# A change to a kernel

A Trainium2 kernel in Tile for eight cores. Each change is traced through the code before it is run; then its result is given, and at the end why.

## The inputs

From the reference program:

~~~python
kernel_name = 'mk_conv_attn_hybrid_d2_conv_nchw256_r2_dcbaa4'
~~~

The reference program's inputs, by name, type and shape, before any split over the cores:

~~~text
x: bfloat16 [4, 128, 32, 32]
L0_conv_Wq: bfloat16 [16, 128]
L0_conv_bq: bfloat16 [16]
L0_conv_Wk: bfloat16 [16, 128]
L0_conv_bk: bfloat16 [16]
L0_conv_Wv: bfloat16 [128, 128]
L0_conv_bv: bfloat16 [128]
L0_conv_gamma: bfloat16 [1]
L1_attn_qkv_w: bfloat16 [128, 2048]
L1_attn_qkv_b: bfloat16 [2048]
L1_attn_lunchbox: bfloat16 [128, 32]
L1_attn_proj_w: bfloat16 [1024, 128]
L1_attn_proj_b: bfloat16 [128]
L1_ffn_router_w: bfloat16 [8, 128]
L1_ffn_w1: bfloat16 [8, 341, 128]
L1_ffn_w2: bfloat16 [8, 128, 341]
L1_ffn_w3: bfloat16 [8, 341, 128]
~~~

## The kernel

This version passes the check below.

~~~python
import concourse.bass as bass
import concourse.tile as tile
from concourse import mybir
from concourse.masks import make_identity
from concourse.replica_groups import get_cc_xor_peer_info
BF = mybir.dt.bfloat16
F32 = mybir.dt.float32
AF = mybir.ActivationFunctionType
OP = mybir.AluOpType
AX = mybir.AxisListType
ET = mybir.EngineType
NE = 8
NH = 341
OFF = (0, 128, 213)
CUT = (0, 256, 384, 512)
OUT = ((0,), (1, 2))
def input_shard_spec():
    return {"x": (("core_a", "core_b"), None, None, None)}
def _popcount(info):
    return bin(info.peer_dma_mask).count("1")
def kernel(tc, ins, outs):
    nc = tc.nc
    out = outs[0][:, :, :, :]
    ins = {k: a[tuple(slice(None) for _ in a.shape)] for k, a in ins.items()}
    with (
        tc.sbuf_pool(name="const", bufs=1) as cp,
        tc.sbuf_pool(name="work", bufs=4) as wp,
        tc.manual_schedule(),
    ):
        _body(tc, nc, ins, out, cp, wp)
def _body(tc, nc, ins, out, cp, wp):
    def sb(name, shape, dt=BF):
        return cp.tile(shape, dt, name=name)
    def route(arm, to_rank):
        return get_cc_xor_peer_info(arm.logical, (arm.logical % 8) ^ to_rank, node_id_4=arm.node_id_4)
    def flat(a):
        return a.rearrange("p a b -> p (a b)")
    ps1 = tc.psum_pool(name="ps1", bufs=1)
    pp = ps1.__enter__()
    S = [pp.tile([128, 2, 512], F32, name=f"S{k}") for k in range(3)]
    K = [pp.tile([128, 512], F32, name=f"K{k}") for k in range(2)]
    KB = [k[:].bitcast(BF) for k in K]
    SB = [flat(k[:]).bitcast(BF) for k in S]
    xs = sb("xs", [128, 2, 512])
    ident = sb("ident", [128, 128])
    perm = sb("perm", [128, 128])
    wqk = sb("wqk", [16, 2, 128])
    bqc = sb("bqc", [16, 1])
    wv = sb("wv", [128, 128])
    gam = sb("gam", [128, 1])
    bvr = sb("bvr", [1, 128])
    pbr = sb("pbr", [1, 128])
    pbb = sb("pbb", [128, 128])
    tpb = sb("tpb", [128, 2, 128], F32)
    qkvw = sb("qkvw", [128, 2, 512])
    brow = sb("brow", [8, 128])
    lb = sb("lb", [128, 32])
    pw = sb("pw", [128, 8, 128])
    rw = sb("rw", [8, 128])
    w1t = sb("w1t", [128, 2656])
    w3t = sb("w3t", [128, 2656])
    wtl = sb("wtl", [128, 2, 128])
    wtt = sb("wtt", [128, 2, 128])
    w2t = sb("w2t", [128, 3, 1024])
    ones = sb("ones", [1, 128])
    junk = sb("junk", [128, 512])
    eps5 = sb("eps5", [128, 1], F32)
    permf = sb("permf", [128, 128], F32)
    xin = ins["x"][0].rearrange("c h w -> c (h w)")
    nc.sync.dma_start(out=wqk[:, 1, :], in_=ins["L0_conv_Wk"])
    for arm in tc.SwitchCoreId([ET.SP], n=128):
        s = arm.logical % 2
        nc.sync.dma_start(out=xs[:, 0, :], in_=xin[:, 512 * s:512 * (s + 1)])
        nc.sync.dma_start(out=xs[:, 1, :], in_=xin[:, 512 * (1 - s):512 * (2 - s)])
    nc.sync.dma_start(out=wv[:], in_=ins["L0_conv_Wv"])
    nc.scalar.dma_start(out=wqk[:, 0, :], in_=ins["L0_conv_Wq"])
    nc.scalar.preload_act_table_set("natural_log_exp_and_others")
    nc.scalar.dma_start(out=rw[:], in_=ins["L1_ffn_router_w"])
    nc.scalar.dma_start(out=lb[:], in_=ins["L1_attn_lunchbox"])
    nc.vector.memset(junk[:], 0.0)
    nc.vector.memset(ones[:], 1.0)
    nc.vector.memset(eps5[:], 1e-5)
    lno = [sb(f"lno{k}", [128, 258]) for k in range(2)]
    for k in range(2):
        nc.vector.memset(lno[k][:, 256:258], 0.0)
    make_identity(nc, ident[:])
    nc.gpsimd.dma_start(out=bqc[:], in_=ins["L0_conv_bq"].unsqueeze(1))
    nc.gpsimd.dma_start(out=gam[:], in_=ins["L0_conv_gamma"].unsqueeze(0).to_broadcast([128, 1]))
    nc.gpsimd.dma_start(out=bvr[:], in_=ins["L0_conv_bv"].unsqueeze(0))
    nc.gpsimd.dma_start(out=pbr[:], in_=ins["L1_attn_proj_b"].unsqueeze(0))
    for arm in tc.SwitchCoreId([ET.Pool], n=128):
        s = arm.logical % 2
        for qv in range(2):
            lo = 1024 * qv + 512 * s
            nc.gpsimd.dma_start(out=qkvw[:, qv, :], in_=ins["L1_attn_qkv_w"][:, lo:lo + 512])
            nc.gpsimd.dma_start(
                out=brow[4 * qv:4 * qv + 4, :],
                in_=ins["L1_attn_qkv_b"][lo:lo + 512].rearrange("(h d) -> h d", h=4),
            )
        for hf in range(2):
            nc.gpsimd.tensor_copy(
                out=perm[:, 64 * hf:64 * hf + 64], in_=ident[:, 64 * (hf ^ s):64 * (hf ^ s) + 64]
            )
    nc.gpsimd.tensor_copy(out=permf[:], in_=perm[:])
    w1f = ins["L1_ffn_w1"].rearrange("e h c -> (e h) c")
    w3f = ins["L1_ffn_w3"].rearrange("e h c -> (e h) c")
    w2f = ins["L1_ffn_w2"].rearrange("e c h -> (e c) h")
    for j in range(3):
        nc.sync.dma_start_transpose(out=w2t[:, j, :], in_=w2f[:, OFF[j]:OFF[j] + 128])
    nc.sync.dma_start_transpose(out=w1t[:], in_=w1f[0:2656, :])
    nc.sync.dma_start_transpose(out=w3t[:], in_=w3f[0:2656, :])
    nc.sync.dma_start(out=pw[:], in_=ins["L1_attn_proj_w"].rearrange("(j d) c -> d j c", j=8))
    nc.sync.dma_start(out=wtl[:, 0, :], in_=w1f[2600:2728, :])
    nc.sync.dma_start(out=wtl[:, 1, :], in_=w3f[2600:2728, :])
    nc.sync.dma_start(out=pbb[:], in_=ins["L1_attn_proj_b"].unsqueeze(0).to_broadcast([128, 128]))
    lnp = [sb(f"lnp{k}", [128, 258]) for k in range(2)]
    NP = len(CUT) - 1
    ya = [sb(f"ya{g}", [128, 8, CUT[o[-1] + 1] - CUT[o[0]]]) for g, o in enumerate(OUT)]
    yo = [sb(f"yo{g}", [128, CUT[o[-1] + 1] - CUT[o[0]]]) for g, o in enumerate(OUT)]
    ccx = tc.collective(
        replica_groups=[list(range(8))], shared_outs=[lnp[0][:], lnp[1][:]] + [y[:] for y in ya], sems=2 + NP
    )
    cc = ccx.__enter__()
    def warm(n, ps, cols=128):
        for _ in range(n):
            nc.tensor.matmul(ps[:, 0:cols], junk[:, 0:128], junk[:, 0:cols], start=True, stop=True)
    a_sb = sb("a_sb", [128, 128])
    b_sb = sb("b_sb", [128, 1], F32)
    u = sb("u", [128, 512])
    wvt = sb("wvt", [128, 128])
    vt = sb("vt", [128, 8, 128])
    gamf = sb("gamf", [128, 1], F32)
    xres = sb("xres", [128, 512])
    warm(5, S[1][:, 1, :], 512)
    warm(1, S[1][:, 1, :])
    nc.tensor.matmul(S[2][:, 0, 0:128], wqk[:, 0, :], wqk[:, 1, :], start=True, stop=True)
    nc.tensor.matmul(S[2][:, 0, 128:129], wqk[:, 1, :], bqc[:], start=True, stop=True)
    nc.vector.tensor_scalar(out=a_sb[:], in0=S[2][:, 0, 0:128], scalar1=0.25, scalar2=None, op0=OP.mult)
    nc.vector.tensor_scalar(out=b_sb[:], in0=S[2][:, 0, 128:129], scalar1=0.25, scalar2=None, op0=OP.mult)
    warm(4, S[1][:, 1, :])
    nc.tensor.matmul(S[1][:, 0, 0:128], a_sb[:], xs[:, 0, 0:128], start=True, stop=True)
    nc.tensor.matmul(S[2][:, 0, 0:384], a_sb[:], xs[:, 0, 128:512], start=True, stop=True)
    nc.tensor.transpose(KB[1][:, 0:128], wv[:], ident[:])
    nc.vector.tensor_scalar(out=u[:, 0:128], in0=S[1][:, 0, 0:128], scalar1=b_sb[:], scalar2=None, op0=OP.add)
    nc.scalar.activation(out=u[:, 128:512], in_=S[2][:, 0, 0:384], func=AF.Identity, bias=b_sb[:])
    nc.vector.tensor_copy(out=wvt[:], in_=KB[1][:, 0:128])
    nc.vector.tensor_copy(out=gamf[:], in_=gam[:])
    rs = sb("rs", [128, 4], F32)
    nmax = sb("nmax", [128, 4], F32)
    rr = sb("rr", [128, 4], F32)
    t = sb("t", [128, 4, 128], F32)
    lnt = sb("lnt", [128, 4, 128])
    mv = sb("mv", [128, 4, 2], F32)
    st = sb("st", [128, 4, 6], F32)
    lv = sb("lv", [128, 4], F32)
    rstd = sb("rstd", [128, 4], F32)
    mv2 = sb("mv2", [128, 4, 2], F32)
    st2 = sb("st2", [128, 4, 6], F32)
    lv2 = sb("lv2", [128, 4], F32)
    rstd2 = sb("rstd2", [128, 4], F32)
    p = [sb(f"p{i}", [128, 1024]) for i in range(4)]
    pt = [sb(f"pt{i}", [128, 8, 128]) for i in range(4)]
    nmr = sb("nmr", [128, 4], F32)
    def scores(i):
        for b in range(2):
            nc.tensor.matmul(S[i % 3][:, b, :], u[:, 128 * i:128 * i + 128], xs[:, b, :], start=True, stop=True)
    def rowmax(i):
        nc.vector.tensor_reduce(
            out=nmax[:, i:i + 1], in_=flat(S[i % 3][:]), axis=AX.X, op=OP.max, negate=True
        )
    def expo(i):
        nc.scalar.activation(
            out=p[i][:], in_=flat(S[i % 3][:]), func=AF.Exp, bias=nmax[:, i:i + 1], accum_out=rs[:, i:i + 1]
        )
    def values(half):
        nc.tensor.matmul(
            K[1 - half][:], ones[:], bvr[:].unsqueeze(1).to_broadcast([1, 4, 128]), start=True, stop=False,
            skip_group_check=True,
        )
        for m in range(4):
            nc.tensor.matmul(
                K[1 - half][:, 128 * m:128 * m + 128], xs[:, half, 128 * m:128 * m + 128], wvt[:], start=False,
                stop=m == 3, skip_group_check=True,
            )
    def values_out(half):
        nc.scalar.activation(
            out=flat(vt[:, 4 * half:4 * half + 4, :]), in_=K[1 - half][:], func=AF.Copy, scale=gamf[:]
        )
    def ptrans(i, m0, m1, ps):
        for m in range(m0, m1):
            nc.tensor.transpose(ps[:, 128 * (m - m0):128 * (m - m0) + 128], p[i][:, 128 * m:128 * m + 128], ident[:])
    def pcopy(i, m0, m1, ps, eng):
        eng(out=flat(pt[i][:, m0:m1, :]), in_=ps[:, 0:128 * (m1 - m0)])
    def o_slot(i):
        return K[i % 2][:, 0:128]
    def attend(i):
        for m in range(8):
            nc.tensor.matmul(o_slot(i), pt[i][:, m, :], vt[:, m, :], start=m == 0, stop=m == 7)
    def recip(i):
        nc.vector.reciprocal(out=rr[:, i:i + 1], in_=rs[:, i:i + 1])
    def t_out(i):
        nc.vector.scalar_tensor_tensor(
            out=t[:, i, :], in0=o_slot(i), scalar=rr[:, i:i + 1], in1=xres[:, 128 * i:128 * i + 128],
            op0=OP.mult, op1=OP.add,
        )
    def bn(src, i, st, mv):
        nc.vector.bn_stats(out=st[:, i, :], in_=src[:, i, :])
    def ag(i, st, mv):
        nc.vector.bn_aggr(out=mv[:, i, :], in_=st[:, i, :])
    def root(i, mv, lv, rstd, n=1):
        j = i + n
        nc.scalar.activation(out=lv[:, i:j], in_=mv[:, i:j, 1], func=AF.Ln, bias=eps5[:])
        nc.scalar.activation(out=rstd[:, i:j], in_=lv[:, i:j], func=AF.Exp, scale=-0.5)
    def norm(dst, src, i, mv, rstd):
        nc.vector.tensor_scalar(
            out=dst[:, i, :], in0=src[:, i, :], scalar1=mv[:, i, 0:1], scalar2=rstd[:, i:i + 1],
            op0=OP.subtract, op1=OP.mult,
        )
    def norm_act(dst, src, i, mv, rstd):
        nc.scalar.activation(
            out=dst[:, i, :], in_=src[:, i, :], func=AF.Identity, scale=rstd[:, i:i + 1], bias=nmr[:, i:i + 1]
        )
    def shift(i, mv, rstd, n=1):
        nc.vector.scalar_tensor_tensor(
            out=nmr[:, i:i + n], in0=mv[:, i:i + n, 0], scalar=-1.0, in1=rstd[:, i:i + n], op0=OP.mult, op1=OP.mult
        )
    def lntrans(k):
        for q in range(2):
            nc.tensor.transpose(BB[2 * k][:, 128 * q:128 * q + 128], lnt[:, 2 * k + q, :], ident[:])
    def lnout(k):
        with nc.allow_low_precision(reason="the sum is an operand of a bf16 matmul"):
            nc.scalar.activation(
                out=lno[k][:, 0:256], in_=BB[2 * k][:, 0:256], func=AF.Copy, accum_out=lno[k][:, 256:257]
            )
    scores(0)
    values(0)
    scores(1)
    values(1)
    scores(2)
    rowmax(0)
    values_out(0)
    expo(0)
    rowmax(1)
    values_out(1)
    expo(1)
    scores(3)
    rowmax(2)
    ptrans(0, 0, 8, KB[1])
    for i in range(4):
        nc.tensor.transpose(KB[0][:, 128 * i:128 * i + 128], xs[:, 0, 128 * i:128 * i + 128], ident[:])
    expo(2)
    rowmax(3)
    expo(3)
    nc.vector.tensor_copy(out=xres[:], in_=KB[0][:, 0:512])
    ptrans(1, 0, 8, SB[1])
    pcopy(0, 0, 8, KB[1], nc.vector.tensor_copy)
    pcopy(1, 0, 8, SB[1], nc.vector.tensor_copy)
    ptrans(2, 0, 4, SB[2])
    ptrans(2, 4, 8, SB[2][:, 1024:2048])
    attend(0)
    pcopy(2, 0, 4, SB[2], nc.vector.tensor_copy)
    pcopy(2, 4, 8, SB[2][:, 1024:2048], nc.scalar.copy)
    nc.vector.reciprocal(out=rr[:], in_=rs[:])
    t_out(0)
    attend(1)
    ptrans(3, 0, 4, SB[0])
    ptrans(3, 4, 8, SB[1])
    pcopy(3, 0, 4, SB[0], nc.scalar.copy)
    bn(t, 0, st, mv)
    t_out(1)
    pcopy(3, 4, 8, SB[1], nc.vector.tensor_copy)
    attend(2)
    attend(3)
    bn(t, 1, st, mv)
    ag(0, st, mv)
    t_out(2)
    ag(1, st, mv)
    root(0, mv, lv, rstd, 2)
    bn(t, 2, st, mv)
    t_out(3)
    ag(2, st, mv)
    root(2, mv, lv, rstd)
    bn(t, 3, st, mv)
    ag(3, st, mv)
    norm(lnt, t, 0, mv, rstd)
    norm(lnt, t, 1, mv, rstd)
    root(3, mv, lv, rstd)
    norm(lnt, t, 2, mv, rstd)
    norm(lnt, t, 3, mv, rstd)
    ps1.__exit__(None, None, None)
    ps2 = tc.psum_pool(name="ps2", bufs=1, reuse_waits="tile")
    pq = ps2.__enter__()
    B = [pq.tile([128, 512], F32, name=f"B{k}") for k in range(8)]
    BB = [k[:].bitcast(BF) for k in B]
    nc.tensor.matmul(B[4][:, 0:8], brow[:], ident[0:8, 0:8], start=True, stop=True)
    nc.tensor.matmul(B[4][:, 8:16], rw[:], ident[0:8, 0:8], start=True, stop=True)
    def m_slot(h):
        return B[(6, 7, 4, 5)[h]][:, 0:128]
    def mix_start(h):
        if h < 2:
            nc.tensor.matmul(m_slot(h), ones[:], pbr[:], start=True, stop=False)
            nc.tensor.matmul(m_slot(h), permf[:], t[:, h, :], start=False, stop=False)
        else:
            nc.tensor.matmul(m_slot(h), permf[:], tpb[:, h - 2, :], start=True, stop=False)
    mix_start(0)
    mix_start(1)
    for j in range(8):
        nc.tensor.matmul(B[4][:, 128:256], ident[:], pw[:, j, :], start=j == 0, stop=j == 7)
    lntrans(0)
    lnout(0)
    if True:
        def send():
            for arm in tc.SwitchCoreId([ET.Pool], n=128):
                r = route(arm, (arm.logical % 8) ^ 1)
                for k in range(2):
                    cc.remote_dma(
                        lnp[k][:], lno[k][:], remote_sem=cc.sems[k], pid=r.peer_pid,
                        routing_id=r.peer_routing_id, dma_engine_mask=r.peer_dma_mask,
                    )
        def receive(k):
            for arm in tc.SwitchCoreId([ET.Pool], n=128):
                r = route(arm, (arm.logical % 8) ^ 1)
                cc.wait_inc(cc.sems[k], _popcount(r), acquire=[lnp[k][:]])
        v = sb("v", [128, 4, 2, 2, 256])
        rwt = sb("rwt", [128, 8])
        bvh = sb("bvh", [128, 4], F32)
        lsum = sb("lsum", [128, 1], F32)
        lsc = sb("lsc", [128, 1], F32)
        bql = sb("bql", [128, 4], F32)
        g = sb("g", [128, 4], F32)
        bvg = sb("bvg", [128, 4])
        pws = sb("pws", [128, 128])
        def vbank(sl, k, b):
            return B[((1, 3), (0, 2), (1, 3), (0, 2))[2 * sl + k][b]]
        def vproj(sl, k, heads=range(4)):
            src = (lno, lnp)[sl][k]
            for h in heads:
                nc.tensor.matmul(
                    vbank(sl, k, h // 2)[:, 256 * (h % 2):256 * (h % 2) + 256], qkvw[:, 1, 128 * h:128 * h + 128],
                    src[:, 0:256], start=True, stop=True,
                )
        def vout(sl, k, b, eng):
            eng(
                out=v[:, 2 * b:2 * b + 2, sl, k, :],
                in_=vbank(sl, k, b)[:, 0:512].rearrange("p (h n) -> p h n", h=2),
            )
        def qproj(sl, k):
            for h in range(4):
                nc.tensor.matmul(
                    B[5][:, h:h + 1], qkvw[:, 0, 128 * h:128 * h + 128], (lno, lnp)[sl][k][:, 256:257],
                    start=sl + k + h == 0, stop=sl + k == 2, skip_group_check=True,
                )
        lntrans(1)
        lnout(1)
        for w in range(2):
            nc.tensor.transpose(BB[4][:, 512 + 128 * w:640 + 128 * w], wtl[:, w, :], ident[:])
        send()
        for i in range(2):
            nc.gpsimd.tensor_tensor(out=tpb[:, i, :], in0=t[:, 2 + i, :], in1=pbb[:], op=OP.add)
        vproj(0, 0)
        qproj(0, 0)
        vout(0, 0, 0, nc.scalar.copy)
        nc.vector.tensor_reduce(out=lsum[:], in_=lb[:], axis=AX.X, op=OP.add)
        nc.vector.tensor_copy(out=bvh[:], in_=B[4][:, 4:8])
        nc.vector.tensor_scalar(out=lsc[:], in0=lsum[:], scalar1=128.0 ** -0.5, scalar2=None, op0=OP.mult)
        nc.vector.tensor_copy(out=rwt[:], in_=B[4][:, 8:16])
        nc.vector.tensor_scalar(
            out=bql[:], in0=B[4][:, 0:4], scalar1=lsc[:], scalar2=1024.0, op0=OP.mult, op1=OP.mult
        )
        nc.vector.tensor_copy(out=pws[:], in_=B[4][:, 128:256])
        nc.vector.tensor_copy(out=flat(wtt[:]), in_=BB[4][:, 512:768])
        vout(0, 0, 1, nc.vector.tensor_copy)
        vproj(0, 1)
        qproj(0, 1)
        vout(0, 1, 0, nc.scalar.copy)
        vout(0, 1, 1, nc.vector.tensor_copy)
        receive(0)
        qproj(1, 0)
        vproj(1, 0, (0, 1))
        vout(1, 0, 0, nc.scalar.copy)
        receive(1)
        qproj(1, 1)
        vproj(1, 1, (0, 1))
        vproj(1, 0, (2, 3))
        vproj(1, 1, (2, 3))
        mix_start(2)
        nc.vector.scalar_tensor_tensor(
            out=g[:], in0=B[5][:, 0:4], scalar=lsc[:], in1=bql[:], op0=OP.mult, op1=OP.add
        )
        pg = [sb(f"pg{h}", [128, 8, 128]) for h in range(4)]
        def scale_proj(h, j0=0, j1=8):
            nc.vector.tensor_scalar(
                out=pg[h][:, j0:j1, :], in0=pw[:, j0:j1, :], scalar1=g[:, h:h + 1], scalar2=None, op0=OP.mult
            )
        nc.gpsimd.tensor_tensor(
            out=flat(pg[3][:]), in0=flat(pw[:]), in1=g[:, 3:4].to_broadcast([128, 1024]), op=OP.mult
        )
        nc.gpsimd.memset(w2t[0:43, 2, :], 0.0)
        scale_proj(0, 0, 4)
        scale_proj(0, 4, 8)
        nc.vector.tensor_tensor(out=bvg[:], in0=bvh[:], in1=g[:], op=OP.mult)
        vout(1, 1, 0, nc.scalar.copy)
        vout(1, 0, 1, nc.scalar.copy)
        scale_proj(1)
        scale_proj(2)
        vout(1, 1, 1, nc.scalar.copy)
        t2b = sb("t2b", [128, 4, 128])
        xn = sb("xn", [128, 4, 128])
        xt = sb("xt", [128, 2, 2, 256])
        def mix(h):
            vh = v[:, h].rearrange("d a b (p j) -> d (a b p) j", j=8)
            for j in range(8):
                nc.tensor.matmul(m_slot(h), vh[:, :, j], pg[h][:, j, :], start=False, stop=False)
            nc.tensor.matmul(
                m_slot(h), bvg[:, h:h + 1].to_broadcast([128, 128]), pws[:], start=False, stop=True
            )
        def stats(h):
            nc.vector.bn_stats(out=st2[:, h, :], in_=m_slot(h))
        def norm2(h):
            nc.vector.tensor_scalar(
                out=xn[:, h, :], in0=m_slot(h), scalar1=mv2[:, h, 0:1], scalar2=rstd2[:, h:h + 1],
                op0=OP.subtract, op1=OP.mult,
            )
        def plain(h):
            nc.scalar.copy(out=t2b[:, h, :], in_=m_slot(h))
        xp = (BB[0], BB[2])
        def xtrans(h):
            for kind, m in ((0, ident), (1, perm)):
                lo = 256 * kind + 128 * (h % 2)
                nc.tensor.transpose(xp[h // 2][:, lo:lo + 128], xn[:, h, :], m[:])
        mix_start(3)
        for h in range(4):
            mix(h)
        stats(0)
        ag(0, st2, mv2)
        root(0, mv2, lv2, rstd2)
        plain(0)
        stats(1)
        ag(1, st2, mv2)
        root(1, mv2, lv2, rstd2)
        plain(1)
        stats(2)
        norm2(0)
        ag(2, st2, mv2)
        root(2, mv2, lv2, rstd2)
        stats(3)
        ag(3, st2, mv2)
        root(3, mv2, lv2, rstd2)
        norm2(1)
        xtrans(0)
        warm(2, B[1], 512)
        norm2(2)
        xtrans(1)
        warm(1, B[1], 512)
        norm2(3)
        nc.scalar.preload_act_table_set("silu_and_others")
        plain(2)
        for kind in range(2):
            nc.vector.tensor_copy(out=xt[:, 0, kind, :], in_=xp[0][:, 256 * kind:256 * kind + 256])
        xtrans(2)
        xtrans(3)
        for kind in range(2):
            nc.vector.tensor_copy(out=xt[:, 1, kind, :], in_=xp[1][:, 256 * kind:256 * kind + 256])
        nc.vector.tensor_copy(out=t2b[:, 3, :], in_=m_slot(3))
        lg = B[3][:, 0:32].rearrange("p (i e) -> p i e", i=4)
        sg = sb("sg", [128, 24, 512])
        hh = sb("hh", [128, 24, 512])
        xe = [sb(f"xe{e}", [128, 512]) for e in range(NE)]
        def wchunk(wt, tail, c):
            e, j = divmod(c, 3)
            if e == NE - 1 and j == 2:
                return wtt[:, tail, :]
            return wt[:, e * NH + OFF[j]:e * NH + OFF[j] + 128]
        def up1_bank(c):
            return B[(0, 1, 2, 7, 3, 4, 0, 1, 2, 7, 3, 4)[c] if c < 12 else (2, 4)[c % 2]]
        def up1_half(c, k):
            nc.tensor.matmul(
                up1_bank(c)[:, 256 * k:256 * k + 256], wchunk(w1t, 0, c), xt[:, k, 1, :], start=True, stop=True
            )
        def up1(c, mm=True, act=True):
            b = up1_bank(c)
            if mm:
                nc.tensor.matmul(b[:, :], wchunk(w1t, 0, c), xt[:, :, 1, :], start=True, stop=True)
            if act:
                nc.scalar.activation(out=sg[:, c, :], in_=b[:, :], func=AF.Silu)
        HP = (4, 9, 14, 18)
        def up3(c):
            b = B[(5, 0, 1)[c % 3]]
            nc.tensor.matmul(b[:, :], wchunk(w3t, 1, c), xe[c // 3][:], start=True, stop=True)
            if c in HP:
                h3 = wp.tile([128, 512], BF, name="h3")
                nc.scalar.copy(out=h3[:, :], in_=b[:, :])
                nc.gpsimd.tensor_tensor(out=hh[:, c, :], in0=sg[:, c, :], in1=h3[:, :], op=OP.mult)
            else:
                nc.vector.tensor_tensor(out=hh[:, c, :], in0=sg[:, c, :], in1=b[:, :], op=OP.mult)
        def y_ps(a):
            return B[(7, 3, 6)[a]][:, 0:CUT[a + 1] - CUT[a]]
        def residual(a):
            n = CUT[a + 1] - CUT[a]
            for q in range(n // 128):
                nc.tensor.matmul(
                    y_ps(a)[:, 128 * q:128 * q + 128], t2b[:, CUT[a] // 128 + q, :], perm[:], start=q == 0,
                    stop=False, skip_group_check=True,
                )
        def down(c, a):
            e, j = divmod(c, 3)
            nc.tensor.matmul(
                y_ps(a), w2t[:, j, 128 * e:128 * e + 128], hh[:, c, CUT[a]:CUT[a + 1]],
                start=False, stop=c == 23, skip_group_check=True,
            )
        for k in range(2):
            for i in (2 * k, 2 * k + 1):
                nc.tensor.matmul(
                    lg[:, i, :], xt[:, k, 0, 128 * (i % 2):128 * (i % 2) + 128], rwt[:], start=True, stop=True
                )
            for c in range(2):
                up1_half(c, k)
        up1(0, mm=False)
        m8 = sb("m8", [128, 4, 8], F32)
        for i in range(4):
            nc.vector.max(out=m8[:, i, :], in_=lg[:, i, :])
        ld = sb("ld", [128, 4, 8], F32)
        nc.vector.tensor_tensor(out=ld[:], in0=lg, in1=m8[:, :, 0:1].to_broadcast([128, 4, 8]), op=OP.subtract)
        sel = sb("sel", [128, 4, 8], F32)
        nc.vector.tensor_tensor(out=sel[:], in0=lg, in1=m8[:, :, 1:2].to_broadcast([128, 4, 8]), op=OP.is_ge)
        th = sb("th", [128, 4, 8], F32)
        nc.scalar.activation(out=th[:], in_=ld[:], func=AF.Tanh, scale=0.5)
        up1(1, mm=False)
        up1(2)
        up1(3)
        for c in range(4, 10):
            up1(c, act=False)
        rc = sb("rc", [128, 4, 8], F32)
        se9 = sb("se9", [128, 4, 8], F32)
        nc.vector.tensor_scalar(out=se9[:], in0=sel[:], scalar1=1e-9, scalar2=None, op0=OP.add)
        nc.vector.tensor_scalar(out=rc[:], in0=th[:], scalar1=-1.0, scalar2=1.0, op0=OP.mult, op1=OP.add)
        nc.vector.reciprocal(out=rc[:], in_=rc[:])
        ws = sb("ws", [128, 4, 8], F32)
        qz = sb("qz", [128, 4, 8], F32)
        nc.vector.scalar_tensor_tensor(
            out=qz[:], in0=rc[:], scalar=0.5, in1=se9[:], op0=OP.subtract, op1=OP.mult
        )
        nc.vector.scalar_tensor_tensor(
            out=ws[:], in0=rc[:], scalar=0.5, in1=sel[:], op0=OP.subtract, op1=OP.mult
        )
        zd = sb("zd", [128, 4], F32)
        nc.vector.tensor_reduce(out=zd[:], in_=qz[:], axis=AX.X, op=OP.add)
        nc.vector.reciprocal(out=zd[:], in_=zd[:])
        gt = sb("gt", [128, 4, 8], F32)
        nc.vector.tensor_tensor(
            out=gt[:], in0=ws[:], in1=zd[:].unsqueeze(2).to_broadcast([128, 4, 8]), op=OP.mult
        )
        xg = [sb(f"xg{e}", [128, 4, 128]) for e in range(NE)]
        def gate(e, lo=0):
            nc.gpsimd.tensor_tensor(
                out=xg[e][:, lo:, :], in0=xn[:, lo:, :], in1=gt[:, lo:, e:e + 1].to_broadcast([128, 4 - lo, 128]),
                op=OP.mult,
            )
        def gated(e):
            ps = B[6][:].bitcast(BF)[:, 0:512]
            for q in range(4):
                nc.tensor.transpose(ps[:, 128 * q:128 * q + 128], xg[e][:, q, :], perm[:])
            nc.vector.tensor_copy(out=xe[e][:], in_=ps)
        gtb = sb("gtb", [128, 4, 8])
        nc.vector.tensor_copy(out=gtb[:], in_=gt[:])
        for i in range(3):
            nc.vector.tensor_scalar(
                out=xg[0][:, i, :], in0=xn[:, i, :], scalar1=gt[:, i, 0:1], scalar2=None, op0=OP.mult
            )
        gate(0, 3)
        gate(1)
        for i in range(4):
            nc.tensor.matmul(B[5][0:8, 128 * i:128 * i + 128], gtb[:, i, :], perm[:], start=True, stop=True)
        gT = sb("gT", [8, 512])
        up1(4, mm=False)
        up1(5, mm=False)
        nc.scalar.copy(out=gT[:], in_=B[5][0:8, :])
        for c in range(6, 10):
            up1(c, mm=False)
        gated(0)
        up1(10)
        up1(11)
        gb = [sb(f"gb{e}", [128, 512]) for e in range(NE)]
        for e in range(2, NE):
            nc.sync.dma_start(
                out=gb[e][:], in_=gT[e:e + 1, :].unsqueeze(1).to_broadcast([1, 128, 512])
            )
        def spread(e):
            nc.gpsimd.tensor_tensor(
                out=xe[e][:].rearrange("c (a n) -> c a n", a=2), in0=xt[:, :, 1, :],
                in1=gb[e][:].rearrange("c (a n) -> c a n", a=2), op=OP.mult,
            )
        spread(2)
        spread(3)
        LAG = 8
        EARLY = {3: ((0, 0),), 4: ((0, 1), (1, 0)), 5: ((1, 1), (2, 0)), 6: ((2, 1), (3, 0)), 7: ((3, 1),)}
        nb = 4
        n1 = 12
        for c in range(24 + LAG):
            if c < 24:
                up3(c)
                if c in HP:
                    for e in ((4, 5), (6, 7), (), ())[HP.index(c)]:
                        spread(e)
                if c == 0:
                    gated(c // 3 + 1)
                while n1 < 24 and n1 - 9 < (4 if c in (2, 3) else min(c, 6 + (c - 6) * 10 / 15)):
                    up1(n1)
                    n1 += 1
            for k, a in EARLY.get(c, ()):
                for b in OUT[a]:
                    if k == 0:
                        residual(b)
                    down(k, b)
            if c >= 4 + LAG:
                k = c - LAG
                down({18: 19, 19: 20, 20: 18}.get(k, k), 0)
            if c > 27:
                down(nb, 1)
                nb += 1
        for c in range(nb, 24):
            down(c, 1)
        for c in range(4, 24):
            down(c, 2)
        of = out.rearrange("b c h w -> c b (h w)").rearrange("c b (s n) -> c b s n", s=2)
        for g, pieces in enumerate(OUT):
            for a in pieces:
                lo = CUT[a] - CUT[pieces[0]]
                (nc.vector.tensor_copy if a == 2 else nc.scalar.copy)(
                    out=yo[g][:, lo:lo + CUT[a + 1] - CUT[a]], in_=y_ps(a)
                )
        for arm in tc.SwitchCoreId([ET.Pool, ET.SP], n=128):
            rank = arm.logical % 8
            for g, pieces in enumerate(OUT):
                lo, hi = CUT[pieces[0]], CUT[pieces[-1] + 1]
                if rank:
                    r = route(arm, 0)
                    for a in pieces:
                        cols = slice(CUT[a] - lo, CUT[a + 1] - lo)
                        cc.remote_dma(
                            ya[g][:, rank, cols], yo[g][:, cols], remote_sem=cc.sems[2 + a], pid=r.peer_pid,
                            routing_id=r.peer_routing_id, dma_engine_mask=r.peer_dma_mask,
                        )
                else:
                    total = sum(
                        _popcount(get_cc_xor_peer_info(arm.logical ^ q, q, node_id_4=arm.node_id_4))
                        for q in range(1, 8)
                    )
                    nc.sync.dma_start(out=of[:, 0, 0, lo:hi], in_=yo[g][:])
                    for a in pieces:
                        cc.wait_inc(cc.sems[2 + a], total, acquire=[ya[g][:]])
                    by = ya[g][:].rearrange("c (b s) n -> c b s n", s=2)
                    nc.sync.dma_start(out=of[:, :, 1, lo:hi], in_=by[:, :, 1, :])
                    nc.sync.dma_start(out=of[:, 1:4, 0, lo:hi], in_=by[:, 1:4, 0, :])
        ccx.__exit__(None, None, None)
        ps2.__exit__(None, None, None)
~~~

## The check

Each version is built for the chip and then run in the instruction-level simulator with its race detector on. The run must end, and the outputs must be finite and agree with the reference within bounds. A version can fail by a data race, a semaphore race, a deadlock, NaN or inf, wrong values, a read of memory that it has not written, or a refusal by the build. The simulator fills memory that was never written with NaN and refuses most reads of bytes that still belong to an earlier tile. Tile gives a tile its slot at its first write; tiles of one tag take their slots in the order in which the code first writes them, while other ready work may be reordered; a deadlock over slots is found when the kernel is built.

## Change 1, to the kernel above

~~~diff
--- before.py
+++ after.py
@@ -72,8 +72,8 @@
         s = arm.logical % 2
         nc.sync.dma_start(out=xs[:, 0, :], in_=xin[:, 512 * s:512 * (s + 1)])
         nc.sync.dma_start(out=xs[:, 1, :], in_=xin[:, 512 * (1 - s):512 * (2 - s)])
-    nc.sync.dma_start(out=wv[:], in_=ins["L0_conv_Wv"])
     nc.scalar.dma_start(out=wqk[:, 0, :], in_=ins["L0_conv_Wq"])
+    nc.scalar.dma_start(out=wv[:], in_=ins["L0_conv_Wv"])
     nc.scalar.preload_act_table_set("natural_log_exp_and_others")
     nc.scalar.dma_start(out=rw[:], in_=ins["L1_ffn_router_w"])
     nc.scalar.dma_start(out=lb[:], in_=ins["L1_attn_lunchbox"])
@@ -131,13 +131,12 @@
     vt = sb("vt", [128, 8, 128])
     gamf = sb("gamf", [128, 1], F32)
     xres = sb("xres", [128, 512])
-    warm(5, S[1][:, 1, :], 512)
-    warm(1, S[1][:, 1, :])
+    warm(4, S[1][:, 1, :], 512)
     nc.tensor.matmul(S[2][:, 0, 0:128], wqk[:, 0, :], wqk[:, 1, :], start=True, stop=True)
-    nc.tensor.matmul(S[2][:, 0, 128:129], wqk[:, 1, :], bqc[:], start=True, stop=True)
     nc.vector.tensor_scalar(out=a_sb[:], in0=S[2][:, 0, 0:128], scalar1=0.25, scalar2=None, op0=OP.mult)
-    nc.vector.tensor_scalar(out=b_sb[:], in0=S[2][:, 0, 128:129], scalar1=0.25, scalar2=None, op0=OP.mult)
     warm(4, S[1][:, 1, :])
+    nc.tensor.matmul(K[0][:, 0:1], wqk[:, 1, :], bqc[:], start=True, stop=True)
+    nc.vector.tensor_scalar(out=b_sb[:], in0=K[0][:, 0:1], scalar1=0.25, scalar2=None, op0=OP.mult)
     nc.tensor.matmul(S[1][:, 0, 0:128], a_sb[:], xs[:, 0, 0:128], start=True, stop=True)
     nc.tensor.matmul(S[2][:, 0, 0:384], a_sb[:], xs[:, 0, 128:512], start=True, stop=True)
     nc.tensor.transpose(KB[1][:, 0:128], wv[:], ident[:])
@@ -350,10 +349,10 @@
                     B[5][:, h:h + 1], qkvw[:, 0, 128 * h:128 * h + 128], (lno, lnp)[sl][k][:, 256:257],
                     start=sl + k + h == 0, stop=sl + k == 2, skip_group_check=True,
                 )
+        for w in range(2):
+            nc.tensor.transpose(BB[5][:, 512 + 128 * w:640 + 128 * w], wtl[:, w, :], ident[:])
         lntrans(1)
         lnout(1)
-        for w in range(2):
-            nc.tensor.transpose(BB[4][:, 512 + 128 * w:640 + 128 * w], wtl[:, w, :], ident[:])
         send()
         for i in range(2):
             nc.gpsimd.tensor_tensor(out=tpb[:, i, :], in0=t[:, 2 + i, :], in1=pbb[:], op=OP.add)
@@ -368,7 +367,7 @@
             out=bql[:], in0=B[4][:, 0:4], scalar1=lsc[:], scalar2=1024.0, op0=OP.mult, op1=OP.mult
         )
         nc.vector.tensor_copy(out=pws[:], in_=B[4][:, 128:256])
-        nc.vector.tensor_copy(out=flat(wtt[:]), in_=BB[4][:, 512:768])
+        nc.vector.tensor_copy(out=flat(wtt[:]), in_=BB[5][:, 512:768])
         vout(0, 0, 1, nc.vector.tensor_copy)
         vproj(0, 1)
         qproj(0, 1)
~~~

### Trace

1. Hunks, in the diff's order.
   - Hunk 1: the load of `wv` moves from the SP queue to the ACT queue, after `wqk[:, 0, :]`.
   - Hunk 2: `warm(5, ..., 512)` and `warm(1, ...)` become `warm(4, ..., 512)`. The `bqc` product moves from `S[2][:, 0, 128:129]` to `K[0][:, 0:1]`, and it and the `b_sb` op now come after the second `warm(4, ...)`.
   - Hunk 3: the two `wtl` transposes move before `lntrans(1)` and write `BB[5][:, 512:768]` instead of `BB[4]`.
   - Hunk 4: the copy into `wtt` reads `BB[5][:, 512:768]`.

2. Hunk 1. Writer: `nc.scalar.dma_start(out=wv[:], in_=ins["L0_conv_Wv"])`. First reader: `nc.tensor.transpose(KB[1][:, 0:128], wv[:], ident[:])`. The load precedes it in code, and Tile tracks the read-after-write through the DMA's completion, whichever queue issues it. `wv` is not a crossbar transpose; all `dma_start_transpose` calls stay on SP, so there is still one transposing stream. Plain copies are legal from ACT, and source and destination are both bf16-sized, as on SP. The SP queue loses one entry and no instruction reads that entry's data except the transpose. Closed.

3. Hunk 2, warm-ups. `warm` writes `S[1][:, 1, 0:512]` with `start=True, stop=True`, from `junk`, which a memset fills first. Is any of this output read? `S[1][:, 0, 0:128]` is what `u` reads; half 1 is rewritten by `scores(1)` with `start=True` over all 512 columns before `rowmax(1)` and `expo(1)` read it. So the count of warm-ups does not reach a value.

4. Hunk 2, `K[0]`. The matmul has `wqk[:, 1, :]` (16 partitions, 128 columns) as stationary operand and `bqc` (16 by 1) as moving operand, so the output is 128 by 1: `K[0][:, 0:1]` fits. It is fp32 in PSUM, one bank. `bqc` comes from the gpsimd DMA and `wqk[:, 1, :]` from SP, both earlier in code.
   The VectorE op reads one PSUM input and writes fp32 SBUF. Readers of `b_sb` are `u[:, 0:128]` and the ACT `Identity` bias, both later in code, so they read the new value.

5. Does something live in `K[0]` then? Its next writer is `values(1)`: `K[1 - half]` with half 1 is `K[0]`, a bias matmul with `start=True` over 512 columns. It comes after `values(0)`, which uses `K[1]`. Tile's write-after-read dependency puts it after the `b_sb` read. `start=True` clears the written-bits of the whole bank, so the stale column 0 is overwritten; the four following `start=False` products add to the bias. Closed by `start=True` on that line.

6. `S[2]` without the extra column: the matmul into `S[2][:, 0, 0:384]` overwrites the `A` product. It depends on `a_sb`, hence on the VectorE read of `S[2][:, 0, 0:128]`. The columns used by `u` are 0 to 383, all written. First-write order in `ps1` was S1, S2, K1, S0, K0; it is now S1, S2, K0, K1, S0. All five tags have `bufs=1` and total 3×2+2 = 8 banks, so each has room whatever the order.

7. Hunk 3, geometry. bf16 columns 512 to 767 of `BB[5]` are bytes 1024 to 1535, fp32 columns 256 to 383. Each transpose is 128 by 128, unit step, even start: the aligned word-pair case in which the Trainium skill's PSUM page puts each element at its own address. `wtl` is loaded on SP, earlier in code.

8. First write of `B[5]` is now the transpose, where it was `qproj(0, 0)`. The `ps1` pool is exited before, and Tile orders reuse of those bytes behind the earlier tiles' accesses. The last readers of `ps1` tiles, such as `t_out(3)` and the `pcopy` calls, are earlier in code and do not wait on anything in `ps2`. No cycle.

9. Does sharing `B[5]` with `qproj` break the accumulation? `qproj` writes `B[5][:, h:h+1]` with `start=sl + k + h == 0`. Order on TensorE: two transposes, `lntrans(1)`, `vproj(0, 0)`, then `qproj(0, 0)`.
   - First trip, h=0: `start=True`, bank bits cleared, column 0 overwritten.
   - h=1, 2, 3: `start=False`, bits clear, so columns 1 to 3 are overwritten.
   - `qproj(0,1)`, `(1,0)`: bits set, added. Last, `(1,1)`: added with `stop=True`.
   The transposes clear the bank's bits too, but they run before the group opens. Had they stayed after `qproj(0, 0)` the partial sums would be lost; the printed order puts them first.

10. Does the `start=True` of h=0 destroy the transposed data before `wtt` is copied? The PSUM page of the Trainium skill states that only bits are cleared and that unwritten bytes keep their data, readable by VectorE. No matmul between touches fp32 columns 256 to 383 of `B[5]`: `qproj` writes 0 to 3, and `mix_start(3)` (columns 0 to 127) comes after `g`. The values survive.

11. Hunk 4 reads while the `qproj` group is open (`stop` comes only at `sl + k == 2`). Could this be refused? The columns read belong to closed transposes, not to the group, and the `qproj` matmuls carry `skip_group_check=True`. The skill also allows a synchronised read amid a group. Reading columns whose bits a later `start` cleared already occurs in `B[4]`: `[:, 0:8]` is written, then `[:, 8:16]` with `start=True`, then 4:8 is read.

12. Bank conflict: VectorE reads `B[5]` for `wtt` between `qproj(0, 0)` and `qproj(0, 1)` in code order. Both are TensorE writes to the same bank at other columns. Tile orders any same-bank pair of two engines within a tensor, so the copy waits for `qproj(0, 0)` and `qproj(0, 1)` waits for the copy.
   Deadlock test: ahead of the copy VectorE has `lsum`, `bvh`, `lsc`, `rwt`, `bql`, `pws`. These need `B[4]` products already issued, and none needs `qproj(0, 1)`. All waits point backward in code order. Closed.

13. What remains in `B[4]`: columns 0 to 16 and 128 to 255, read into `bvh`, `rwt`, `bql`, `pws`, then `mix_start(2)` with `start=True` on columns 0 to 127. No reader of `BB[4]` columns 512 to 767 is left. `wtt` is used by `wchunk` for e=7, j=2 with the same layout as before: tail 0 from `w1f`, tail 1 from `w3f`.

14. Weighing. No fault was found. The riskiest new access is the `wtt` copy from `B[5]` inside the open `qproj` group. It is closed by the transposes being issued before the only `start=True` of `qproj`, by data outliving a bit clear, and by Tile's same-bank ordering. What is left is a builder or simulator rule on reads beside an open group, which the lines do not show. The forecast is a pass.

Verdict before the run: it passes the check (chance of passing: 88 in 100).

### Result

The version passed the check.

## Why change 1 passed

A near version produced NaN or inf:

~~~text
concourse.bass_interp.WorkerFailure: Worker process crashed during simulation: 1 (exit code 1), 2 (exit code 1), 3 (exit code 1), 4 (exit code 1), 5 (exit code 1), 6 (exit code 1), 7 (exit code 1), 8 (exit code 1)
Worker 1 raised bass_rust.NonfiniteError: B5_1384 has 1 nan elements, 0.0030517578125%
(The other workers' errors are in this exception's `raised`, and on stderr.)
~~~

From that version to this one:

~~~diff
--- before.py
+++ after.py
@@ -351,5 +351,5 @@
                 )
         for w in range(2):
-            nc.tensor.transpose(BB[5][:, 128 * w:128 * w + 128], wtl[:, w, :], ident[:])
+            nc.tensor.transpose(BB[5][:, 512 + 128 * w:640 + 128 * w], wtl[:, w, :], ident[:])
         lntrans(1)
         lnout(1)
@@ -368,5 +368,5 @@
         )
         nc.vector.tensor_copy(out=pws[:], in_=B[4][:, 128:256])
-        nc.vector.tensor_copy(out=flat(wtt[:]), in_=BB[5][:, 0:256])
+        nc.vector.tensor_copy(out=flat(wtt[:]), in_=BB[5][:, 512:768])
         vout(0, 0, 1, nc.vector.tensor_copy)
         vproj(0, 1)
~~~

The change puts the `wtl` transposes in the bank that `qproj` accumulates in, and `qproj(0, 0)` runs between them and the copy into `wtt`. The code decides the case: the two byte ranges must be disjoint. `BB[5][:, 512 + 128 * w:640 + 128 * w]` is bytes 1024 to 1535, fp32 columns 256 to 383; `qproj` writes `B[5][:, h:h+1]`, fp32 columns 0 to 3, bytes 0 to 15.

The `start=True` of the first `qproj` matmul clears the bank's written-bits, but by the PSUM skill page it leaves bytes it does not write.

The near version transposed into `BB[5][:, 0:256]`, bytes 0 to 511. There `qproj(0, 0)` overwrote bf16 columns 0 to 7 with four fp32 values before `in_=BB[5][:, 0:256]` read them. The message reports 1 NaN element, 0.0030517578125%, hence 32768 elements in all, which is 128 × 256, the shape of that read. The message names only the tile; likely one 16-bit half of an fp32 `qproj` value read as a bf16 NaN. Both differing lines move the data clear of columns 0 to 3. Before the change `BB[4]` held the transposes, away from `qproj`.

On a chip. No chip run of this version is shown, and a pass in the simulator leaves that open.

The trace in hindsight. Steps 9 and 10 decided it: the transposes precede the only `start=True`, and `qproj` writes columns 0 to 3 while the `wtt` data lies in 256 to 383. The near run confirms that this separation is what matters.

Step 13 is false in one number: "columns 0 to 16" of `B[4]`; the slices `0:8` and `8:16` cover columns 0 to 15. Step 9's "Had they stayed after `qproj(0, 0)`" is false in its premise: in the kernel before the change the `wtl` transposes also came before `qproj(0, 0)`, after `lnout(1)`. Step 12's "These need `B[4]` products" is false for `lsum` and `lsc`, which derive from `lb` alone; the deadlock argument does not rest on it. The other counts hold: bytes 1024 to 1535, eight banks in `ps1`, the `start` and `stop` trips.

The result settles step 14's doubt: neither builder nor simulator refuses a read beside the open `qproj` group here. Step 14 rightly marked that rule as unseen.

To carry over. When a transpose result moves into a PSUM bank that an accumulation also uses, convert both column ranges to bytes under their own dtypes and check that no write issued between the transpose and its copy falls in that range; by the PSUM page, a cleared written-bit alone does not lose the data.
